# A change to a kernel

A Trainium2 kernel in raw Bass. Each change is traced through the code before it is run; then its result is given, and at the end why.

## The inputs

From the reference program:

~~~python
kernel_name = 'mk_metaformer_d4_conv_nchw256_r4_406051'
~~~

The reference program's inputs, by name, type and shape:

~~~text
x: float32 [8, 64, 16, 16]
L0_conv_Wq: float32 [64, 64]
L0_conv_bq: float32 [64]
L0_conv_Wk: float32 [64, 64]
L0_conv_bk: float32 [64]
L0_conv_Wv: float32 [128, 64]
L0_conv_bv: float32 [128]
L0_conv_Wf: float32 [64, 64]
L0_conv_bf: float32 [64]
L0_conv_bn_gamma: float32 [64]
L0_conv_bn_beta: float32 [64]
L0_conv_bn_mean: float32 [64]
L0_conv_bn_var: float32 [64]
L0_ffn_router_w: float32 [8, 64]
L0_ffn_w1: float32 [8, 64, 64]
L0_ffn_b1: float32 [8, 64]
L0_ffn_w2: float32 [8, 64, 64]
L0_ffn_b2: float32 [8, 64]
L1_conv_qkv_w: float32 [192, 64]
L1_conv_qkv_b: float32 [192]
L1_conv_fc_w: float32 [4, 4]
L1_conv_fc_b: float32 [4]
L1_conv_ln_g: float32 [16]
L1_conv_ln_b: float32 [16]
L1_conv_proj_w: float32 [64, 64]
L1_conv_proj_b: float32 [64]
L1_ffn_gate_w: float32 [64, 16]
L1_ffn_gate_b: float32 [16]
L1_ffn_w1: float32 [16, 64, 128]
L1_ffn_w2: float32 [16, 64, 128]
L1_ffn_w3: float32 [16, 128, 64]
L2_conv_phi_w: float32 [24, 256]
L2_conv_phi_b: float32 [24]
L2_conv_rms_w: float32 [256]
L2_conv_alpha_pre: float32 [1]
L2_conv_alpha_post: float32 [1]
L2_conv_alpha_res: float32 [1]
L2_conv_conv_w: float32 [64, 64, 3, 3]
L2_conv_conv_b: float32 [64]
L2_ffn_router_w: float32 [8, 64]
L2_ffn_w1: float32 [8, 64, 64]
L2_ffn_b1: float32 [8, 64]
L2_ffn_w2: float32 [8, 64, 64]
L2_ffn_b2: float32 [8, 64]
L3_conv_codebook: float32 [256, 64]
L3_ffn_gate_w: float32 [64, 8]
L3_ffn_gate_b: float32 [8]
L3_ffn_W1: float32 [8, 64, 128]
L3_ffn_b1: float32 [8, 128]
L3_ffn_W2: float32 [8, 128, 64]
L3_ffn_b2: float32 [8, 64]
~~~

## The kernel

This version passes the check below. Parts that the changes do not touch are left out, as marked.

~~~python
import concourse.bass as bass
from concourse import mybir
from contextlib import ExitStack
B, C, H, W = 8, 64, 16, 16
P = 128
NT = B * H * W // P
HALF = NT // 2
NPIX = H * W
DILS = (1, 2, 4, 8)
PADX = 8
CODES = 256
EPS_C, EPS_T = 1e-6, 1e-5
MOE = [dict(E=8, D2=64, act="gelu", skip=True, norm=True, swiglu=False),
       dict(E=16, D2=128, act="silu", skip=False, norm=True, swiglu=True),
       dict(E=8, D2=64, act="gelu", skip=True, norm=True, swiglu=False),
       dict(E=8, D2=128, act="gelu", skip=False, norm=False, swiglu=False)]
PACKS = {
    "c0": [("wqkv", P, 256), ("xT", P, NT * C), ("bqkv", P, 256), ("ident", P, P), ("headmask", P, 128),
           ("headmean", P, P), ("blockmask", P, 16)],
    "c1": [("xR", P, NT * C), ("wf", P, 64), ("bf", P, 64), ("bng", P, 64), ("bnb", P, 64),
           ("bnm", P, 64), ("bnv", P, 64)],
    "r": [("rw0", P, 8), ("rw1", P, 16), ("rw2", P, 8), ("rw3", P, 8), ("gb1", P, 16), ("gb3", P, 8),
# ... lines 23 to 30 left out
    "m2": [("w1_2", P, 512), ("w2_2", P, 256)],
    "m3": [("w1_3", P, 1024), ("w2_3", P, 512)],
}
STAGED = ("m0", "m1", "m2", "m3")
WSCALE = 64.0
CSCALE = 16.0
SPLIT = [("c0", "wqkv"), ("r", "rw0"), ("m0", "w1_0"), ("m0", "w2_0"), ("l1", "qkvw"), ("r", "rw1"), ("m1", "w1_1"),
         ("m1", "wu_1"), ("m1", "w2_1"), ("l2", "convw"), ("r", "rw2"), ("m2", "w1_2"), ("m2", "w2_2"), ("l2", "cbT"),
         ("r", "rw3"), ("m3", "w1_3"), ("m3", "w2_3")]
WIDE = ["w1_1", "wu_1", "w2_1", "convw", "w1_3"]
HALF_PACK = [("identh", P, P), ("rowshift", P, 3 * P), ("sel0", 16, 4 * P), ("sel1", 32, 16 * P), ("sel3", 16, 8 * P)]
def pack_columns(spec):
    at, where = 0, {}
    for name, rows, cols in spec:
        where[name] = (at, rows, cols)
        at += cols
    return where, at
def metaformer(nc: bass.Bass, dram, codebook, out):
    fp32, fp16, i32, u32 = mybir.dt.float32, mybir.dt.float16, mybir.dt.int32, mybir.dt.uint32
    ALU = mybir.AluOpType
    ACT = mybir.ActivationFunctionType
    AX = mybir.AxisListType.X
    ctx = ExitStack()
    with ctx:
        def sb(name, shape, dt=fp32):
            return ctx.enter_context(nc.sbuf_tensor(name, shape, dt))
        def sem(name):
            return ctx.enter_context(nc.semaphore(name))
        packs, K = {}, {}
# ... lines 60 to 74 left out
        WH, WL = {}, {}
# ... lines 76 to 79 left out
        res = sb("res", [P, NT, C])
# ... lines 81 to 86 left out
        veps = sb("veps", [P, 64])
        rstd = sb("rstd", [P, 64])
        seed = sb("seed", [P, 64], i32)
        qkv = kvx_mem[:, 0:NT * 256].rearrange("p (t c) -> p t c", c=256)
        big = sb("big", [P, 2 * 2304])
# ... lines 92 to 127 left out
        phis = sb("phis", [64, 24])
        co = sb("co", [P, 24])
        hx = sb("hx", [P, 24])
        rs4 = sb("rs4", [P, 4])
        sc = sb("sc", [P, 8])
        cbs = sb("cbs", [P, 64])
        cb2 = big[:, 0:CODES]
        code_norm = sb("code_norm", [1, 2, CODES], fp16)
        minus = sb("minus", [1, P], fp16)
        nd = kvx_mem[:, 0:NT * CODES].rearrange("p (a c) -> p a c", a=NT)
        mx8 = sb("mx8", [P, NT, 8])
        ix8 = sb("ix8", [P, NT, 8], u32)
        zz = sb("zz", [P, NT])
        zq = kvx_mem[:, NT * CODES:NT * (CODES + C)].rearrange("p (t c) -> p t c", c=C)
        rl = sb("rl", [P, NT, 16])
        rp = sb("rp", [P, NT, 16])
# ... lines 144 to 147 left out
        c2 = sb("c2", [P, NT, 32], fp16)
        cT = sb("cT", [32, NT * P], fp16)
        b2s = sb("b2s", [16, 2, 64], fp16)
        b2f = sb("b2f", [16, 64])
        DEPTH = 8
        HIGH_LAG, LOW_LAG, LAG = 2, 3, 5
        ring = DEPTH * 512
        g = kvx_mem[:, 0:ring].rearrange("p (a c) -> p a c", a=DEPTH)
        gw = kvx_mem[:, ring:2 * ring].rearrange("p (a c) -> p a c", a=DEPTH)
        gh = kvx_mem[:, 2 * ring:5 * ring // 2].bitcast(fp16).rearrange("p (a c) -> p a c", a=DEPTH)
        gl = kvx_mem[:, 5 * ring // 2:3 * ring].bitcast(fp16).rearrange("p (a c) -> p a c", a=DEPTH)
        u = big[:, 0:ring].rearrange("p (a c) -> p a c", a=DEPTH)
        bank = [ctx.enter_context(nc.psum_tensor(f"bank{i}", [P, 512], fp32)) for i in range(8)]
        loaded = {pk: sem("loaded_" + pk) for pk in packs}
        S = {n: sem(n) for n in (
            "vec_step src_ready high_ready low_ready halves_T chan_act chan_vec wide_scaled wide_high wsplit_high wsplit "
            "consts_set qkv_out qkv_in sq_ready qk_normed q_T q_chan kv_out kv_sq "
            "norm_begun kvn_out heads_ready gate_out gmax_ready gexp_ready gated wf_in wf_out "
            "logits_out sub_ready exp_ready comb_ready comb_T comb_act comb_vec b2_ready "
            "h_out act_out branch_in cb_out weighted unit_high unit_low_vec unit_low_pool second_out acc_in "
            "qk_pool qk_pool_used values_summed pv_pool kv1_out kv1_in shift_out shift_in att_sub att_exp stk_ready mix_set mix_out pb_out pbias_in "
            "cent_ready fsq_ready proj_out "
            "pads_set stack_T stack_act xsum_ready pool_out phis_ready poolT_in co_out cz_ready "
            "ce_ready conv_out cb_sq norm_out norm_set zz_ready dot_out nd_ready max_ready idx_ready gathered0 gathered1 gathered2 gathered3 stored").split()}
        block = ctx.enter_context(nc.Block())
        chunks = 4
        SPL = ["ln0", "ln1", "ln2", "stk", "fln", "ln3", "ln4", "ln5", "ln6", "ln7"]
        TRN = [x for x in SPL if x != "ln4"]
        units = [m["E"] * m["D2"] // P for m in MOE]
        first_unit = [chunks * sum(units[:m]) for m in range(4)]
        def tiles(h, i, k):
            return slice(2 * i + h, 2 * (i + k) + h - 1, 2)
        def low_on_pool(m, k):
            return MOE[m]["swiglu"] or k % 2 == 1
        def lows(m, k, pool):
            before = sum(low_on_pool(a, b) == pool for a in range(m) for b in range(chunks * units[a]))
            return before + sum(low_on_pool(m, b) == pool for b in range(k + 1))
        AFTER_MOE = ("ln2", "ln4", "ln6")
        TAP_ROWS = (1, 0, 2)
        BY_VECTOR = ((0, 0), (1, 0), (2, 0), (2, 1))
        BY_POOL = [(a, i) for a in range(3) for i in range(4) if (a, i) not in BY_VECTOR]
        def logit_products(engine, buffer, r, i):
            for s in range(3):
                x0 = PADX + (s - 1) * DILS[i]
                last = engine.tensor_tensor(buffer.rearrange("p (x s c) -> p x s c", s=3, c=16)[:, :, s, :],
                                            q1[:, :, 16 * i:16 * i + 16],
                                            kvx[:, r, x0:x0 + NT, 0, 16 * i:16 * i + 16], ALU.mult)
            return last
        def value_products(engine, buffer, i):
            pv = buffer.rearrange("p (x c t) -> p x c t", c=16, t=9)
            for t in range(9):
                r, s = t // 3, t % 3
                x0 = PADX + (s - 1) * DILS[i]
                last = engine.tensor_tensor(
                    pv[:, :, :, t].rearrange("p x (h c) -> p x h c", h=2),
                    le[:, :, i, :, t].unsqueeze(3).broadcast_to([P, NT, 2, 8]),
                    kvx[:, r, x0:x0 + NT, 1, 16 * i:16 * i + 16].rearrange("p x (h c) -> p x h c", h=2), ALU.mult)
            return last
        value_buffers = (big[:, 0:2304], big[:, 2304:4608], pool_prod[:, :], big[:, 0:2304])
        @block.sync
        def _(sp):
            for pk in ("c0", "r", "m1", "l2", "m3"):
                sp.dma_start(packs[pk], dram[pk]).then_inc(loaded[pk], 16)
            for c in range(chunks):
                sp.wait_ge(S["acc_in"], 3 * chunks + c + 1)
                t = slice(4 * c, 4 * c + 4)
                sp.dma_start(out[:, t, :], res[:, t, :]).then_inc(S["stored"], 16)
            sp.wait_ge(S["stored"], 16 * chunks)
        @block.gpsimd
        def _(pool):
            nc.gpsimd.memset(ones[:, :], 1.0).then_inc(S["consts_set"], 1)
            nc.gpsimd.memset(zrow[:, :], 0.0).then_inc(S["consts_set"], 1)
            nc.gpsimd.memset(probe[:, :], 0.0).then_inc(S["consts_set"], 1)
            nc.gpsimd.memset(minus[:, :], -WSCALE / 2).then_inc(S["consts_set"], 1)
            narrow = [name for _, name in SPLIT if name not in WIDE]
            for pk, name in SPLIT:
# ... lines 224 to 229 left out
                if name in WIDE:
                    pool.wait_ge(S["wide_high"], WIDE.index(name) + 1)
                else:
                    n = narrow.index(name)
# ... lines 234 to 240 left out
            def unit_lows(m):
                for k in range(chunks * units[m]):
                    if low_on_pool(m, k):
                        n = first_unit[m] + k
                        pool.wait_ge(S["unit_high"], n + 1)
                        nc.gpsimd.tensor_tensor(gl[:, n % DEPTH, :], gw[:, n % DEPTH, :], gh[:, n % DEPTH, :],
                                                ALU.subtract).then_inc(S["unit_low_pool"], 1)
            unit_lows(0)
            pool.wait_ge(S["second_out"], chunks * units[0])
            for x in (0, PADX + NT):
                nc.gpsimd.memset(kvx[:, :, x:x + PADX, :, :].rearrange("p r x a c -> p r (x a c)"), 0.0)\
# ... lines 252 to 267 left out
            unit_lows(1)
            nc.gpsimd.tensor_tensor(cb2, K["cbT"], K["cbT"], ALU.mult).then_inc(S["cb_sq"], 1)
            unit_lows(2)
            for x in range(NT):
# ... lines 272 to 278 left out
        def _(act):
            for pk in ("c1", "half", "m0", "l1", "m2"):
                act.dma_start(packs[pk], dram[pk]).then_inc(loaded[pk], 16)
            def high(name, c, src=xn):
                act.wait_ge(S["src_ready"], chunks * SPL.index(name) + c + 1)
                nc.scalar.activation(xt[:, 4 * c:4 * c + 4, 0, :], src[:, 4 * c:4 * c + 4, :], ACT.Copy)\
                    .then_inc(S["high_ready"], 1)
            def split(name):
                src = {"stk": stk, "fln": fx}.get(name, xn)
                for c in range(2 if name in AFTER_MOE else 0, chunks):
                    high(name, c, src)
                if name in TRN:
                    act.wait_ge(S["halves_T"], 2 * TRN.index(name) + 1)
                    nc.scalar.activation(xs[:, 0:1024], bank[6][:, :].bitcast(fp16), ACT.Copy)\
                        .then_inc(S["chan_act"], 1)
            def load_table(function):
                act.wait_ge(S["consts_set"], 3)
                nc.scalar.activation(probe[:, 1:2], probe[:, 0:1], function)
            def moe(m):
                cfg = MOE[m]
                E = cfg["E"]
                act.wait_ge(S["sub_ready"], m + 1)
                nc.scalar.activation(rp[:, :, 0:E], rl[:, :, 0:E], ACT.Exp).then_inc(S["exp_ready"], 1)
                load_table(ACT.Silu if cfg["swiglu"] else ACT.Gelu)
                act.wait_ge(S["comb_T"], 2 * m + 1)
                nc.scalar.activation(cT[0:2 * E, 0:1024], bank[4][0:2 * E, :].bitcast(fp16), ACT.Copy)\
                    .then_inc(S["comb_act"], 1)
                N = chunks * units[m]
                for k in range(N + LAG + 1):
                    n = first_unit[m] + k
                    if k == N + 3 and m < 3:
                        high(f"ln{2 * m + 2}", 0)
                        high(f"ln{2 * m + 2}", 1)
                    if k < N:
                        act.wait_ge(S["h_out"], n + 1)
                        if n >= DEPTH:
                            act.wait_ge(S["second_out"], n - DEPTH + 1)
                        if cfg["swiglu"]:
                            nc.scalar.activation(g[:, n % DEPTH, :], bank[k % 2][:, :], ACT.Silu, scale=1 / WSCALE)\
                                .then_inc(S["act_out"], 1)
                        else:
                            nc.scalar.activation(g[:, n % DEPTH, :], bank[k % 4][:, :], ACT.Gelu,
                                                 bias=K[f"b1_{m}"][:, k % units[m]:k % units[m] + 1],
                                                 scale=1 / WSCALE).then_inc(S["act_out"], 1)
                    if HIGH_LAG <= k < N + HIGH_LAG:
                        n -= HIGH_LAG
                        act.wait_ge(S["weighted"], n + 1)
                        nc.scalar.activation(gh[:, n % DEPTH, :], gw[:, n % DEPTH, :], ACT.Copy)\
                            .then_inc(S["unit_high"], 1)
            def wide_high(n):
                act.wait_ge(S["wide_scaled"], n + 1)
                nc.scalar.activation(WH[WIDE[n]], K[WIDE[n]], ACT.Copy).then_inc(S["wide_high"], 1)
            split("ln0")
            act.wait_ge(S["qkv_in"], 8)
            nc.scalar.activation(big[:, 0:2048].rearrange("p (t c) -> p t c", c=P), qkv[:, :, 0:P], ACT.Square)\
                .then_inc(S["sq_ready"], 1)
            wide_high(0)
            wide_high(1)
            for j in range(2):
                act.wait_ge(S["q_T"], j + 1)
                nc.scalar.activation(qC[:, 4 * j:4 * j + 4, :], bank[6 + j][:, :], ACT.Copy)\
                    .then_inc(S["q_chan"], 1)
            wide_high(2)
            wide_high(3)
            wide_high(4)
            act.wait_ge(S["gmax_ready"], 1)
            for j in range(4):
                nc.scalar.activation(eg[:, j, :], bank[2 + j // 2][:, 256 * (j % 2):256 * (j % 2) + 256], ACT.Exp,
                                     bias=small[:, 4 + j:5 + j], scale=1.0 / 128,
                                     accum_out=small[:, 8 + j:9 + j]).then_inc(S["gexp_ready"], 1)
            split("ln1")
            act.wait_ge(loaded["r"], 16)
            act.wait_ge(S["wsplit"], len(SPLIT))
            moe(0)
            load_table(ACT.Exp)
            split("ln2")
            for n in range(8):
                i, r = n // 2, 2 * (n % 2)
                act.wait_ge(S["shift_out"], n + 1)
                for kv in range(2):
                    nc.scalar.activation(kvx[:, r, PADX:PADX + NT, kv, 16 * i:16 * i + 16],
                                         bank[n][:, :].rearrange("p (x a c) -> p x a c", a=2, c=16)[:, :, kv, :],
                                         ACT.Copy).then_inc(S["shift_in"], 1)
            act.wait_ge(S["att_sub"], 1)
            nc.scalar.activation(le[:, :, :, :, :], lg[:, :, :, :, :], ACT.Exp, scale=8 ** -0.5)\
                .then_inc(S["att_exp"], 1)
            split("stk")
            act.wait_ge(S["cent_ready"], 1)
            nc.scalar.activation(fq[:, :, :], fx[:, :, :], ACT.Square).then_inc(S["fsq_ready"], 1)
            split("fln")
# ... lines 369 to 393 left out
        def _(dve):
            V = nc.vector
            steps = [0]
            def seq(ins):
                steps[0] += 1
                ins.then_inc(S["vec_step"], 1)
                dve.wait_ge(S["vec_step"], steps[0])
            def bc(ap, n):
                return ap.unsqueeze(len(ap.shape)).broadcast_to(list(ap.shape) + [n])
            def row(ap, n):
                return ap.unsqueeze(1).broadcast_to([ap.shape[0], n] + list(ap.shape[1:]))
            def guess(dst, src, n):
                bits = seed[:, 0:n]
                seq(V.tensor_scalar(bits, src.bitcast(i32), 1, None, ALU.arith_shift_right))
                return V.tensor_scalar(dst.bitcast(i32), bits, -1.0, float(0x5F3759DF), ALU.mult, ALU.add)
            def rsqrt(dst, src, n):
                seq(guess(dst, src, n))
                bits = seed[:, 0:n]
                tmp = bits.bitcast(fp32)
                for _ in range(3):
                    seq(V.scalar_tensor_tensor(tmp, dst, -0.5, dst, ALU.mult, ALU.mult))
                    seq(V.tensor_tensor(tmp, tmp, src, ALU.mult))
                    seq(V.scalar_tensor_tensor(dst, tmp, 1.5, dst, ALU.add, ALU.mult))
            def low(name, c, src=xn):
                t = slice(4 * c, 4 * c + 4)
                dve.wait_ge(S["high_ready"], chunks * SPL.index(name) + c + 1)
                V.tensor_tensor(xt[:, t, 1, :], src[:, t, :], xt[:, t, 0, :], ALU.subtract)\
                    .then_inc(S["low_ready"], 1)
            def split(name):
                src = {"stk": stk, "fln": fx}.get(name, xn)
                for c in range(2 if name in AFTER_MOE else 0, chunks):
                    low(name, c, src)
                if name in TRN:
                    dve.wait_ge(S["halves_T"], 2 * TRN.index(name) + 2)
                    V.tensor_copy(xs[:, 1024:2048], bank[7][:, :].bitcast(fp16)).then_inc(S["chan_vec"], 1)
            def stats(src, x0, x1, eps, signal=False):
                for x in range(x0, x1):
                    last = V.bn_stats(bst[:, x, :], src[:, x, :])
                    if x == x0 and signal:
                        last.then_inc(S["norm_begun"], 1)
                seq(last)
                for x in range(x0, x1):
                    last = V.bn_aggr(mv[:, x, :], bst[:, x, :])
                seq(last)
                seq(V.tensor_scalar_add(veps[:, x0:x1], mv[:, x0:x1, 1], eps))
            def normed(src, x0, x1):
                seq(V.tensor_tensor(xn[:, x0:x1, :], src[:, x0:x1, :], bc(mv[:, x0:x1, 0], C), ALU.subtract))
                for x in range(x0, x1, 4):
                    V.tensor_tensor(xn[:, x:x + 4, :], xn[:, x:x + 4, :], bc(rstd[:, x:x + 4], C), ALU.mult)\
                        .then_inc(S["src_ready"], 1)
            def ln(s, src, eps):
                x0 = 8 if f"ln{s}" in AFTER_MOE else 0
                stats(src, x0, NT, eps, signal=True)
                rsqrt(rstd[:, x0:NT], veps[:, x0:NT], NT - x0)
                normed(src, x0, NT)
                dve.wait_ge(S["src_ready"], chunks * SPL.index(f"ln{s}") + chunks)
                split(f"ln{s}")
            def routing(m):
                cfg = MOE[m]
                E = cfg["E"]
                L, Pb, Kk, O1, O2 = (a[:, :, 0:E] for a in (rl, rp, rk, o1, o2))
                mxl, sm, m1, m2, r1, den = (a[:, :] for a in rm)
                rank = row(K["rank8" if E == 8 else "rank16"], NT)
                dve.wait_ge(S["logits_out"], m + 1)
                src = bank[5][:, 0:NT * E].rearrange("p (t e) -> p t e", e=E)
                if f"gb{m}" in K:
                    seq(V.scalar_tensor_tensor(L, src, 1 / WSCALE, row(K[f"gb{m}"], NT), ALU.mult, ALU.add))
                else:
                    seq(V.tensor_scalar_mul(L, src, 1 / WSCALE))
                seq(V.tensor_reduce(mxl, L, AX, ALU.max))
                V.tensor_tensor(L, L, bc(mxl, E), ALU.subtract).then_inc(S["sub_ready"], 1)
                if cfg["skip"]:
                    V.tensor_tensor(base[:, :, :], res[:, :, :], xn[:, :, :], ALU.add)
                dve.wait_ge(S["exp_ready"], m + 1)
                seq(V.tensor_reduce(sm, Pb, AX, ALU.add))
                seq(V.reciprocal(sm, sm))
                seq(V.tensor_tensor(Pb, Pb, bc(sm, E), ALU.mult))
                seq(V.tensor_reduce(m1, Pb, AX, ALU.max))
                seq(V.tensor_tensor(Kk, Pb, bc(m1, E), ALU.is_equal))
                seq(V.tensor_tensor(Kk, Kk, rank, ALU.mult))
                seq(V.tensor_reduce(r1, Kk, AX, ALU.max))
                seq(V.tensor_tensor(O1, Kk, bc(r1, E), ALU.is_equal))
                seq(V.scalar_tensor_tensor(L, O1, -2.0, Pb, ALU.mult, ALU.add))
                seq(V.tensor_reduce(m2, L, AX, ALU.max))
                seq(V.tensor_tensor(Kk, L, bc(m2, E), ALU.is_equal))
                seq(V.tensor_tensor(Kk, Kk, rank, ALU.mult))
                seq(V.tensor_reduce(r1, Kk, AX, ALU.max))
                seq(V.tensor_tensor(O2, Kk, bc(r1, E), ALU.is_equal))
                seq(V.tensor_tensor(O1, O1, O2, ALU.add))
                if cfg["norm"]:
                    seq(V.tensor_tensor(den, m1, m2, ALU.add))
                    if m != 1:
                        seq(V.tensor_scalar_max(den, den, 1e-12))
                    seq(V.reciprocal(den, den))
                    seq(V.tensor_tensor(Pb, Pb, bc(den, E), ALU.mult))
                seq(V.tensor_tensor(Pb, Pb, O1, ALU.mult))
                hi, lo = c2[:, :, 0:E], c2[:, :, E:2 * E]
                seq(V.tensor_scalar_mul(hi, Pb, CSCALE))
                V.scalar_tensor_tensor(lo, Pb, CSCALE, hi, ALU.mult, ALU.subtract).then_inc(S["comb_ready"], 1)
                if f"b2_{m}" in K:
                    seq(V.tensor_scalar_mul(b2s[:, 0, :], K[f"b2_{m}"], WSCALE))
                    V.scalar_tensor_tensor(b2s[:, 1, :], K[f"b2_{m}"], WSCALE, b2s[:, 0, :], ALU.mult, ALU.subtract)\
                        .then_inc(S["b2_ready"], 1)
                dve.wait_ge(S["comb_T"], 2 * m + 2)
                V.tensor_copy(cT[0:2 * E, 1024:2048], bank[5][0:2 * E, :].bitcast(fp16)).then_inc(S["comb_vec"], 1)
            def moe(m):
                cfg = MOE[m]
                routing(m)
                U = units[m]
                N = chunks * U
                for k in range(N + LAG + 1):
                    n = first_unit[m] + k
                    if k < N:
                        dve.wait_ge(S["act_out"], n + 1)
                        src = g[:, n % DEPTH, :]
                        if cfg["swiglu"]:
                            V.tensor_tensor(u[:, n % DEPTH, :], src, bank[2 + k % 2][:, :], ALU.mult)\
                                .then_inc(S["branch_in"], 1)
                            dve.wait_ge(S["branch_in"], k + 1)
                            src = u[:, n % DEPTH, :]
                        dve.wait_ge(S["cb_out"], n + 1)
                        V.tensor_tensor(gw[:, n % DEPTH, :], src, bank[4 + k % 2][:, :], ALU.mult)\
                            .then_inc(S["weighted"], 1)
                    if LOW_LAG <= k < N + LOW_LAG and not low_on_pool(m, k - LOW_LAG):
                        n -= LOW_LAG
                        dve.wait_ge(S["unit_high"], n + 1)
                        V.tensor_tensor(gl[:, n % DEPTH, :], gw[:, n % DEPTH, :], gh[:, n % DEPTH, :],
                                        ALU.subtract).then_inc(S["unit_low_vec"], 1)
                    if k == N and m < 3:
                        rsqrt(rstd[:, 0:8], veps[:, 0:8], 8)
                        normed(res, 0, 8)
                    if k == N + LAG and m < 3:
                        low(f"ln{2 * m + 2}", 0)
                        low(f"ln{2 * m + 2}", 1)
                    if k == LAG + 2 * U + 1 and m < 3:
                        dve.wait_ge(S["acc_in"], m * chunks + 2)
                        stats(res, 0, 8, EPS_C)
                    if k > LAG and (k - LAG) % U == 0:
                        c = (k - LAG) // U - 1
                        dve.wait_ge(S["second_out"], first_unit[m] + U * (c + 1))
                        src = base if cfg["skip"] else res
                        t = slice(4 * c, 4 * c + 4)
                        acc = bank[6 + c % 2][:, 0:256].rearrange("p (t c) -> p t c", c=C)
                        V.scalar_tensor_tensor(res[:, t, :], acc, 1 / (WSCALE * CSCALE), src[:, t, :],
                                               ALU.mult, ALU.add).then_inc(S["acc_in"], 1)
                dve.wait_ge(S["acc_in"], (m + 1) * chunks)
            dve.wait_ge(loaded["c0"], 16)
            ln(0, K["xT"].rearrange("p (t c) -> p t c", c=C), EPS_C)
            dve.wait_ge(loaded["c1"], 16)
            seq(V.tensor_scalar_add(small[:, :], K["bnv"], 1e-5))
            rsqrt(bns[:, :], small[:, :], 64)
            seq(V.tensor_tensor(bns[:, :], bns[:, :], K["bng"], ALU.mult))
# ... lines 546 to 719 left out
            M = hx[:, 8:24].rearrange("p (a b) -> p a b", b=4)
            MT = hx[:, 8:24].rearrange("p (a b) -> p b a", b=4)
# ... lines 722 to 759 left out
            normed(res, 0, NT)
            dve.wait_ge(S["src_ready"], chunks * SPL.index("ln7") + chunks)
            split("ln7")
            moe(3)
        @block.tensor
        def _(pe):
            T = nc.tensor
            ident = K["ident"]
            def transposed(name):
                for j in range(2):
                    if name in AFTER_MOE:
                        pe.wait_ge(S["acc_in"], chunks * AFTER_MOE.index(name) + 3 + j)
                    for x in range(8):
                        if x % 4 == 0:
                            pe.wait_ge(S["low_ready"], chunks * SPL.index(name) + 2 * j + x // 4 + 1)
                        mm = T.transpose(bank[6 + j][:, :].bitcast(fp16)[:, P * x:P * x + P],
                                         xt[:, 8 * j + x, :, :].rearrange("p a c -> p (a c)"), K["identh"])
                    mm.then_inc(S["halves_T"], 1)
            def chan_ready(name):
                pe.wait_ge(S["chan_act"], TRN.index(name) + 1)
                pe.wait_ge(S["chan_vec"], TRN.index(name) + 1)
            def project(dst, x, name):
                T.matmul(dst, xs[:, P * x:P * x + P], WH[name], start=True, stop=False)
                return T.matmul(dst, xs[:, P * x:P * x + P], WL[name], start=False, stop=True)
            def keep_warm(n, unused=7):
                for _ in range(n):
                    T.matmul(bank[unused][:, :], xs[:, 0:P], xs[:, 0:512], start=True, stop=True)
            def warm_for_norm(s, n):
                pe.wait_ge(S["norm_begun"], s + 1)
                keep_warm(n, unused=2)
            def split_weights(name):
                pe.wait_ge(S["wsplit"], [b for _, b in SPLIT].index(name) + 1)
            def moe(m):
                cfg = MOE[m]
                E, U = cfg["E"], units[m]
                sel = K["sel1" if m == 1 else "sel3" if m == 3 else "sel0"]
                N = chunks * U
                n0 = first_unit[m]
                ahead = 0 if cfg["swiglu"] else 1
                def first(k):
                    n, c, un = n0 + k, k // U, k % U
                    hb = 2 if cfg["swiglu"] else 4
                    if k >= hb:
                        pe.wait_ge(S["act_out"], n - hb + 1)
                    if cfg["swiglu"] and k >= 2:
                        pe.wait_ge(S["branch_in"], k - 1)
                    x = xs[:, 512 * c:512 * c + 512]
                    names = [(f"w1_{m}", bank[k % hb])] + ([("wu_1", bank[2 + k % 2])] if cfg["swiglu"] else [])
                    for name, dst in names:
                        T.matmul(dst[:, :], WH[name][:, P * un:P * un + P], x, start=True, stop=False)
                        mm = T.matmul(dst[:, :], WL[name][:, P * un:P * un + P], x, start=False, stop=True)
                    mm.then_inc(S["h_out"], 1)
                def spread(k):
                    n, c, un = n0 + k, k // U, k % U
                    if k >= 2:
                        pe.wait_ge(S["weighted"], n - 1)
                    T.matmul(bank[4 + k % 2][:, :], sel[:, P * un:P * un + P], cT[0:2 * E, 512 * c:512 * c + 512],
                             start=True, stop=True).then_inc(S["cb_out"], 1)
                def second(k):
                    n, c, un = n0 + k, k // U, k % U
                    out_bank = bank[6 + c % 2]
                    if un == 0:
                        if m * chunks + c >= 2:
                            pe.wait_ge(S["acc_in"], m * chunks + c - 1)
                        if not cfg["swiglu"]:
                            for t in range(4):
                                for b in range(2):
                                    T.matmul(out_bank[:, 64 * t:64 * t + 64],
                                             cT[0:2 * E, 512 * c + P * t:512 * c + P * t + P], b2s[:, b, :],
                                             start=(t == 0 and b == 0), stop=False, skip_group_check=True)
                    pe.wait_ge(S["unit_high"], n + 1)
                    for part, a in ((gh, 0), (gl, 1)):
                        if a == 1:
                            on_pool = low_on_pool(m, k)
                            pe.wait_ge(S["unit_low_pool" if on_pool else "unit_low_vec"], lows(m, k, on_pool))
                        for t in range(4):
                            for b, w in ((0, WH), (1, WL)):
                                mm = T.matmul(out_bank[:, 64 * t:64 * t + 64],
                                              part[:, n % DEPTH, P * t:P * t + P],
                                              w[f"w2_{m}"][:, 64 * un:64 * un + 64],
                                              start=(cfg["swiglu"] and un == 0 and t == 0 and a == 0 and b == 0),
                                              stop=(un == U - 1 and a == 1), skip_group_check=True)
                    mm.then_inc(S["second_out"], 1)
                chan_ready(f"ln{2 * m + 1}")
                split_weights(f"w2_{m}")
                for x in range(NT):
                    mm = project(bank[5][:, E * x:E * x + E], x, f"rw{m}")
                mm.then_inc(S["logits_out"], 1)
                first(0)
                first(1)
                keep_warm(20)
                pe.wait_ge(S["comb_ready"], m + 1)
                for j in range(2):
                    for x in range(8):
                        mm = T.transpose(bank[4 + j][0:2 * E, :].bitcast(fp16)[:, P * x:P * x + P],
                                         c2[:, 8 * j + x, 0:2 * E], K["identh"])
                    mm.then_inc(S["comb_T"], 1)
                keep_warm(6)
                pe.wait_ge(S["comb_act"], m + 1)
                pe.wait_ge(S["comb_vec"], m + 1)
                if not cfg["swiglu"]:
                    pe.wait_ge(S["b2_ready"], [1, 0, 2, 3][m])
                for k in range(N + LAG):
                    if 2 <= k + ahead < N:
                        first(k + ahead)
                    if k < N:
                        spread(k)
                    if k >= LAG:
                        second(k - LAG)
            pe.wait_ge(loaded["half"], 16)
            transposed("ln0")
            chan_ready("ln0")
            split_weights("wqkv")
            for n in range(8):
                if n >= 4:
                    pe.wait_ge(S["qkv_in"], n - 3)
                for e in range(2):
                    mm = project(bank[n % 4][:, 256 * e:256 * e + 256], 2 * n + e, "wqkv")
                mm.then_inc(S["qkv_out"], 1)
            keep_warm(22, unused=5)
            pe.wait_ge(S["qk_normed"], 1)
            for i in range(HALF):
                mm = T.transpose(bank[6 + i // 4][:, P * (i % 4):P * (i % 4) + P],
                                 q1[:, 2 * i:2 * i + 2, :], ident)
                if i % 4 == 3:
                    mm.then_inc(S["q_T"], 1)
            pe.wait_ge(S["qk_normed"], 2)
            for h in range(2):
                for j in range(4):
                    for e in range(2):
                        tt = 2 * (2 * j + e) + h
                        mm = T.matmul(bank[4][64 * h:64 * h + 64, P * j:P * j + P], qkv[:, tt, 64:128],
                                      qkv[:, tt, 128:256], start=(j == 0 and e == 0), stop=(j == 3 and e == 1),
                                      skip_group_check=True)
            mm.then_inc(S["kv_out"], 1)
            pe.wait_ge(S["kv_sq"], 1)
            T.matmul(bank[5][:, 0:64], K["headmean"], kvs[:, :], start=True, stop=True).then_inc(S["kvn_out"], 1)
            pe.wait_ge(S["q_chan"], 2)
            keep_warm(12, unused=7)
            pe.wait_ge(S["heads_ready"], 1)
            for bd, b0 in ((bdg, 2), (bdc, 0)):
                for j in range(4):
                    mm = T.matmul(bank[b0 + j // 2][:, 256 * (j % 2):256 * (j % 2) + 256], bd[:, j, :, :].rearrange("p a c -> p (a c)"),
                                  qC[:, 2 * j:2 * j + 2, :], start=True, stop=True)
            mm.then_inc(S["gate_out"], 1)
            keep_warm(12, unused=7)
            pe.wait_ge(S["gated"], 4)
            pe.wait_ge(S["wf_in"], 1)
            pe.wait_ge(S["consts_set"], 1)
            for h in range(2):
                q = slice(64 * h, 64 * h + 64)
                for j in range(2):
# ... lines 912 to 914 left out
                    for x in range(8):
                        mm = T.matmul(bank[2 * h + j][q, 64 * x:64 * x + 64],
                                      qkg[q, :, :].rearrange("p j (y x) -> p (j y) x", x=W)[:, :, 8 * j + x],
                                      wfs[q, :], start=False, stop=True, skip_group_check=True)
            mm.then_inc(S["wf_out"], 1)
            warm_for_norm(1, 20)
            transposed("ln1")
# ... lines 922 to 1014 left out
def kernel(**inputs):
# ... lines 1016 to 1031 left out
    for name, src in (("bf", "bf"), ("bng", "bn_gamma"), ("bnb", "bn_beta"), ("bnm", "bn_mean"), ("bnv", "bn_var")):
# ... lines 1033 to 1058 left out
    parts["lng"] = np.tile(v["L1_conv_ln_g"], 8)[:, None]
    parts["lnb"] = np.broadcast_to(np.tile(v["L1_conv_ln_b"], 8)[:, None], (P, P))
# ... lines 1061 to 1069 left out
    parts["cbT"] = two(v["L3_conv_codebook"].T)
    parts["halfones"] = np.concatenate([np.ones((64, P), np.float32), np.zeros((64, P), np.float32)])
    parts["blockmask"] = (np.arange(P)[:, None] // 8 == np.arange(16)[None, :]).astype(np.float32)
    parts["identh"] = np.eye(P)
    parts["rowshift"] = np.concatenate([(b[:, None] == b[None, :]) & (y[:, None] == y[None, :] + r)
                                        for r in (-1, 0, 1)], axis=1)
    for name, E, per, size in (("sel0", 8, 2, 1.0), ("sel1", 16, 1, 1 / WSCALE), ("sel3", 8, 1, 1.0)):
        expert = np.arange(E // per * P) // (P // per)
        parts[name] = (np.tile(np.arange(E), 2)[:, None] == expert[None, :]) * size
    def pack(spec, dtype):
        where, width = pack_columns(spec)
        a = np.zeros((P, width), dtype)
        for name, (at, rows, cols) in where.items():
            a[0:rows, at:at + cols] = parts[name].astype(dtype) if dtype != np.float32 else parts[name]
        return a
# ... lines 1085 to 1090 left out
    for name, a in arrays.items():
        dram[name[3:]] = nc.dram_tensor(name, a.shape, mybir.dt.from_np(a.dtype), kind="ExternalInput").ap()
    codebook = dram.pop("codebook")
    out = nc.dram_tensor("out_tokens", (P, NT, C), mybir.dt.float32, kind="ExternalOutput").ap()
# ... lines 1095 to 1099 left out
~~~

## The check

Each version is built for the chip and then run in the instruction-level simulator with its race detector on. The run must end, and the outputs must be finite and agree with the reference within bounds. A version can fail by a data race, a semaphore race, a deadlock, NaN or inf, wrong values, a read of memory that it has not written, or a refusal by the build. The simulator fills memory that was never written with NaN and refuses most reads of bytes that still belong to an earlier tile.

## Change 1, to the kernel above

~~~diff
--- before.py
+++ after.py
@@ -34,11 +34,12 @@
 STAGED = ("m0", "m1", "m2", "m3")
 WSCALE = 64.0
 CSCALE = 16.0
+SPREAD = [0, 2, 3]
 SPLIT = [("c0", "wqkv"), ("r", "rw0"), ("m0", "w1_0"), ("m0", "w2_0"), ("l1", "qkvw"), ("r", "rw1"), ("m1", "w1_1"),
          ("m1", "wu_1"), ("m1", "w2_1"), ("l2", "convw"), ("r", "rw2"), ("m2", "w1_2"), ("m2", "w2_2"), ("l2", "cbT"),
          ("r", "rw3"), ("m3", "w1_3"), ("m3", "w2_3")]
 WIDE = ["w1_1", "wu_1", "w2_1", "convw", "w1_3"]
-HALF_PACK = [("identh", P, P), ("rowshift", P, 3 * P), ("sel0", 16, 4 * P), ("sel1", 32, 16 * P), ("sel3", 16, 8 * P)]
+HALF_PACK = [("identh", P, P), ("rowshift", P, 3 * P), ("sel0", 16, 4 * P), ("sel3", 16, 8 * P)]
 def pack_columns(spec):
     at, where = 0, {}
     for name, rows, cols in spec:
@@ -131,7 +132,7 @@
         rs4 = sb("rs4", [P, 4])
         sc = sb("sc", [P, 8])
         cbs = sb("cbs", [P, 64])
-        cb2 = big[:, 0:CODES]
+        cb2 = big[:, 1024:1024 + CODES]
         code_norm = sb("code_norm", [1, 2, CODES], fp16)
         minus = sb("minus", [1, P], fp16)
         nd = kvx_mem[:, 0:NT * CODES].rearrange("p (a c) -> p a c", a=NT)
@@ -156,7 +157,7 @@
         gw = kvx_mem[:, ring:2 * ring].rearrange("p (a c) -> p a c", a=DEPTH)
         gh = kvx_mem[:, 2 * ring:5 * ring // 2].bitcast(fp16).rearrange("p (a c) -> p a c", a=DEPTH)
         gl = kvx_mem[:, 5 * ring // 2:3 * ring].bitcast(fp16).rearrange("p (a c) -> p a c", a=DEPTH)
-        u = big[:, 0:ring].rearrange("p (a c) -> p a c", a=DEPTH)
+        weighed = big[:, 0:512].rearrange("p (a t c) -> p a t c", a=2, t=4)
         bank = [ctx.enter_context(nc.psum_tensor(f"bank{i}", [P, 512], fp32)) for i in range(8)]
         loaded = {pk: sem("loaded_" + pk) for pk in packs}
         S = {n: sem(n) for n in (
@@ -164,7 +165,7 @@
             "consts_set qkv_out qkv_in sq_ready qk_normed q_T q_chan kv_out kv_sq "
             "norm_begun kvn_out heads_ready gate_out gmax_ready gexp_ready gated wf_in wf_out "
             "logits_out sub_ready exp_ready comb_ready comb_T comb_act comb_vec b2_ready "
-            "h_out act_out branch_in cb_out weighted unit_high unit_low_vec unit_low_pool second_out acc_in "
+            "h_out act_out cb_out weighted scaled_out out_in unit_high unit_low_vec unit_low_pool second_out acc_in "
             "qk_pool qk_pool_used values_summed pv_pool kv1_out kv1_in shift_out shift_in att_sub att_exp stk_ready mix_set mix_out pb_out pbias_in "
             "cent_ready fsq_ready proj_out "
             "pads_set stack_T stack_act xsum_ready pool_out phis_ready poolT_in co_out cz_ready "
@@ -177,6 +178,8 @@
         first_unit = [chunks * sum(units[:m]) for m in range(4)]
         def tiles(h, i, k):
             return slice(2 * i + h, 2 * (i + k) + h - 1, 2)
+        def spreads(m):
+            return chunks * sum(units[a] for a in SPREAD if a < m)
         def low_on_pool(m, k):
             return MOE[m]["swiglu"] or k % 2 == 1
         def lows(m, k, pool):
@@ -209,7 +212,7 @@
             for pk in ("c0", "r", "m1", "l2", "m3"):
                 sp.dma_start(packs[pk], dram[pk]).then_inc(loaded[pk], 16)
             for c in range(chunks):
-                sp.wait_ge(S["acc_in"], 3 * chunks + c + 1)
+                sp.wait_ge(S["acc_in"], SPREAD.index(3) * chunks + c + 1)
                 t = slice(4 * c, 4 * c + 4)
                 sp.dma_start(out[:, t, :], res[:, t, :]).then_inc(S["stored"], 16)
             sp.wait_ge(S["stored"], 16 * chunks)
@@ -300,9 +303,10 @@
                 act.wait_ge(S["sub_ready"], m + 1)
                 nc.scalar.activation(rp[:, :, 0:E], rl[:, :, 0:E], ACT.Exp).then_inc(S["exp_ready"], 1)
                 load_table(ACT.Silu if cfg["swiglu"] else ACT.Gelu)
-                act.wait_ge(S["comb_T"], 2 * m + 1)
-                nc.scalar.activation(cT[0:2 * E, 0:1024], bank[4][0:2 * E, :].bitcast(fp16), ACT.Copy)\
-                    .then_inc(S["comb_act"], 1)
+                if m in SPREAD:
+                    act.wait_ge(S["comb_T"], 2 * SPREAD.index(m) + 1)
+                    nc.scalar.activation(cT[0:2 * E, 0:1024], bank[4][0:2 * E, :].bitcast(fp16), ACT.Copy)\
+                        .then_inc(S["comb_act"], 1)
                 N = chunks * units[m]
                 for k in range(N + LAG + 1):
                     n = first_unit[m] + k
@@ -487,6 +491,8 @@
                     seq(V.reciprocal(den, den))
                     seq(V.tensor_tensor(Pb, Pb, bc(den, E), ALU.mult))
                 seq(V.tensor_tensor(Pb, Pb, O1, ALU.mult))
+                if m not in SPREAD:
+                    return
                 hi, lo = c2[:, :, 0:E], c2[:, :, E:2 * E]
                 seq(V.tensor_scalar_mul(hi, Pb, CSCALE))
                 V.scalar_tensor_tensor(lo, Pb, CSCALE, hi, ALU.mult, ALU.subtract).then_inc(S["comb_ready"], 1)
@@ -494,24 +500,22 @@
                     seq(V.tensor_scalar_mul(b2s[:, 0, :], K[f"b2_{m}"], WSCALE))
                     V.scalar_tensor_tensor(b2s[:, 1, :], K[f"b2_{m}"], WSCALE, b2s[:, 0, :], ALU.mult, ALU.subtract)\
                         .then_inc(S["b2_ready"], 1)
-                dve.wait_ge(S["comb_T"], 2 * m + 2)
+                dve.wait_ge(S["comb_T"], 2 * SPREAD.index(m) + 2)
                 V.tensor_copy(cT[0:2 * E, 1024:2048], bank[5][0:2 * E, :].bitcast(fp16)).then_inc(S["comb_vec"], 1)
             def moe(m):
                 cfg = MOE[m]
                 routing(m)
                 U = units[m]
                 N = chunks * U
+                if cfg["swiglu"]:
+                    gated_units(m)
+                    return
                 for k in range(N + LAG + 1):
                     n = first_unit[m] + k
                     if k < N:
                         dve.wait_ge(S["act_out"], n + 1)
                         src = g[:, n % DEPTH, :]
-                        if cfg["swiglu"]:
-                            V.tensor_tensor(u[:, n % DEPTH, :], src, bank[2 + k % 2][:, :], ALU.mult)\
-                                .then_inc(S["branch_in"], 1)
-                            dve.wait_ge(S["branch_in"], k + 1)
-                            src = u[:, n % DEPTH, :]
-                        dve.wait_ge(S["cb_out"], n + 1)
+                        dve.wait_ge(S["cb_out"], spreads(m) + k + 1)
                         V.tensor_tensor(gw[:, n % DEPTH, :], src, bank[4 + k % 2][:, :], ALU.mult)\
                             .then_inc(S["weighted"], 1)
                     if LOW_LAG <= k < N + LOW_LAG and not low_on_pool(m, k - LOW_LAG):
@@ -526,7 +530,7 @@
                         low(f"ln{2 * m + 2}", 0)
                         low(f"ln{2 * m + 2}", 1)
                     if k == LAG + 2 * U + 1 and m < 3:
-                        dve.wait_ge(S["acc_in"], m * chunks + 2)
+                        dve.wait_ge(S["acc_in"], SPREAD.index(m) * chunks + 2)
                         stats(res, 0, 8, EPS_C)
                     if k > LAG and (k - LAG) % U == 0:
                         c = (k - LAG) // U - 1
@@ -536,7 +540,36 @@
                         acc = bank[6 + c % 2][:, 0:256].rearrange("p (t c) -> p t c", c=C)
                         V.scalar_tensor_tensor(res[:, t, :], acc, 1 / (WSCALE * CSCALE), src[:, t, :],
                                                ALU.mult, ALU.add).then_inc(S["acc_in"], 1)
-                dve.wait_ge(S["acc_in"], (m + 1) * chunks)
+                dve.wait_ge(S["acc_in"], (SPREAD.index(m) + 1) * chunks)
+            def gated_units(m):
+                U, N, n0 = units[m], chunks * units[m], first_unit[m]
+                for k in range(N + LAG + 1):
+                    if k < N:
+                        dve.wait_ge(S["act_out"], n0 + k + 1)
+                        V.scalar_tensor_tensor(gw[:, (n0 + k) % DEPTH, :], g[:, (n0 + k) % DEPTH, :], CSCALE / WSCALE,
+                                               bank[2 + k % 2][:, :], ALU.mult, ALU.mult).then_inc(S["weighted"], 1)
+                    j = k - LAG - 1
+                    if j >= 0:
+                        t = slice(4 * (j // U), 4 * (j // U) + 4)
+                        dve.wait_ge(S["out_in"], j + 1)
+                        add = V.tensor_tensor(res[:, t, :], res[:, t, :], weighed[:, j % 2, :, :], ALU.add)
+                        seq(add)
+                    j = k - LAG
+                    if 0 <= j < N:
+                        c, e = j // U, j % U
+                        dve.wait_ge(S["second_out"], n0 + j + 1)
+                        V.scalar_tensor_tensor(weighed[:, j % 2, :, :],
+                                               bank[4 + j % 4][:, 0:256].rearrange("p (t c) -> p t c", c=C),
+                                               1 / (WSCALE * CSCALE), bc(rp[:, 4 * c:4 * c + 4, e], C),
+                                               ALU.mult, ALU.mult).then_inc(S["out_in"], 1)
+                    if k == LAG + 2 * U + 1:
+                        stats(res, 0, 8, EPS_C)
+                    if k == N:
+                        rsqrt(rstd[:, 0:8], veps[:, 0:8], 8)
+                        normed(res, 0, 8)
+                    if k == N + LAG:
+                        low(f"ln{2 * m + 2}", 0)
+                        low(f"ln{2 * m + 2}", 1)
             dve.wait_ge(loaded["c0"], 16)
             ln(0, K["xT"].rearrange("p (t c) -> p t c", c=C), EPS_C)
             dve.wait_ge(loaded["c1"], 16)
@@ -768,7 +801,7 @@
             def transposed(name):
                 for j in range(2):
                     if name in AFTER_MOE:
-                        pe.wait_ge(S["acc_in"], chunks * AFTER_MOE.index(name) + 3 + j)
+                        pe.wait_ge(S["acc_in"], chunks * SPREAD.index(AFTER_MOE.index(name)) + 3 + j)
                     for x in range(8):
                         if x % 4 == 0:
                             pe.wait_ge(S["low_ready"], chunks * SPL.index(name) + 2 * j + x // 4 + 1)
@@ -792,7 +825,7 @@
             def moe(m):
                 cfg = MOE[m]
                 E, U = cfg["E"], units[m]
-                sel = K["sel1" if m == 1 else "sel3" if m == 3 else "sel0"]
+                sel = K["sel3" if m == 3 else "sel0"]
                 N = chunks * U
                 n0 = first_unit[m]
                 ahead = 0 if cfg["swiglu"] else 1
@@ -802,7 +835,7 @@
                     if k >= hb:
                         pe.wait_ge(S["act_out"], n - hb + 1)
                     if cfg["swiglu"] and k >= 2:
-                        pe.wait_ge(S["branch_in"], k - 1)
+                        pe.wait_ge(S["weighted"], n - 1)
                     x = xs[:, 512 * c:512 * c + 512]
                     names = [(f"w1_{m}", bank[k % hb])] + ([("wu_1", bank[2 + k % 2])] if cfg["swiglu"] else [])
                     for name, dst in names:
@@ -817,16 +850,17 @@
                              start=True, stop=True).then_inc(S["cb_out"], 1)
                 def second(k):
                     n, c, un = n0 + k, k // U, k % U
-                    out_bank = bank[6 + c % 2]
-                    if un == 0:
-                        if m * chunks + c >= 2:
-                            pe.wait_ge(S["acc_in"], m * chunks + c - 1)
-                        if not cfg["swiglu"]:
-                            for t in range(4):
-                                for b in range(2):
-                                    T.matmul(out_bank[:, 64 * t:64 * t + 64],
-                                             cT[0:2 * E, 512 * c + P * t:512 * c + P * t + P], b2s[:, b, :],
-                                             start=(t == 0 and b == 0), stop=False, skip_group_check=True)
+                    out_bank = bank[4 + k % 4 if cfg["swiglu"] else 6 + c % 2]
+                    if cfg["swiglu"] and k >= 4:
+                        pe.wait_ge(S["out_in"], k - 3)
+                    if un == 0 and not cfg["swiglu"]:
+                        if SPREAD.index(m) * chunks + c >= 2:
+                            pe.wait_ge(S["acc_in"], SPREAD.index(m) * chunks + c - 1)
+                        for t in range(4):
+                            for b in range(2):
+                                T.matmul(out_bank[:, 64 * t:64 * t + 64],
+                                         cT[0:2 * E, 512 * c + P * t:512 * c + P * t + P], b2s[:, b, :],
+                                         start=(t == 0 and b == 0), stop=False, skip_group_check=True)
                     pe.wait_ge(S["unit_high"], n + 1)
                     for part, a in ((gh, 0), (gl, 1)):
                         if a == 1:
@@ -837,8 +871,9 @@
                                 mm = T.matmul(out_bank[:, 64 * t:64 * t + 64],
                                               part[:, n % DEPTH, P * t:P * t + P],
                                               w[f"w2_{m}"][:, 64 * un:64 * un + 64],
-                                              start=(cfg["swiglu"] and un == 0 and t == 0 and a == 0 and b == 0),
-                                              stop=(un == U - 1 and a == 1), skip_group_check=True)
+                                              start=(cfg["swiglu"] and t == 0 and a == 0 and b == 0),
+                                              stop=(a == 1 and (cfg["swiglu"] or un == U - 1)),
+                                              skip_group_check=True)
                     mm.then_inc(S["second_out"], 1)
                 chan_ready(f"ln{2 * m + 1}")
                 split_weights(f"w2_{m}")
@@ -848,21 +883,21 @@
                 first(0)
                 first(1)
                 keep_warm(20)
-                pe.wait_ge(S["comb_ready"], m + 1)
-                for j in range(2):
-                    for x in range(8):
-                        mm = T.transpose(bank[4 + j][0:2 * E, :].bitcast(fp16)[:, P * x:P * x + P],
-                                         c2[:, 8 * j + x, 0:2 * E], K["identh"])
-                    mm.then_inc(S["comb_T"], 1)
-                keep_warm(6)
-                pe.wait_ge(S["comb_act"], m + 1)
-                pe.wait_ge(S["comb_vec"], m + 1)
-                if not cfg["swiglu"]:
-                    pe.wait_ge(S["b2_ready"], [1, 0, 2, 3][m])
+                if m in SPREAD:
+                    pe.wait_ge(S["comb_ready"], SPREAD.index(m) + 1)
+                    for j in range(2):
+                        for x in range(8):
+                            mm = T.transpose(bank[4 + j][0:2 * E, :].bitcast(fp16)[:, P * x:P * x + P],
+                                             c2[:, 8 * j + x, 0:2 * E], K["identh"])
+                        mm.then_inc(S["comb_T"], 1)
+                    keep_warm(6)
+                    pe.wait_ge(S["comb_act"], SPREAD.index(m) + 1)
+                    pe.wait_ge(S["comb_vec"], SPREAD.index(m) + 1)
+                    pe.wait_ge(S["b2_ready"], SPREAD.index(m) + 1)
                 for k in range(N + LAG):
                     if 2 <= k + ahead < N:
                         first(k + ahead)
-                    if k < N:
+                    if k < N and m in SPREAD:
                         spread(k)
                     if k >= LAG:
                         second(k - LAG)
@@ -1073,7 +1108,7 @@
     parts["identh"] = np.eye(P)
     parts["rowshift"] = np.concatenate([(b[:, None] == b[None, :]) & (y[:, None] == y[None, :] + r)
                                         for r in (-1, 0, 1)], axis=1)
-    for name, E, per, size in (("sel0", 8, 2, 1.0), ("sel1", 16, 1, 1 / WSCALE), ("sel3", 8, 1, 1.0)):
+    for name, E, per, size in (("sel0", 8, 2, 1.0), ("sel3", 8, 1, 1.0)):
         expert = np.arange(E // per * P) // (P // per)
         parts[name] = (np.tile(np.arange(E), 2)[:, None] == expert[None, :]) * size
     def pack(spec, dtype):
~~~

### Trace

1. Hunks in order.
- `SPREAD = [0, 2, 3]` is new; `sel1` leaves `HALF_PACK` and `parts`.
- `cb2` moves to `big[:, 1024:1280]`; `u` (4096 columns of `big`) gives way to `weighed`, `big[:, 0:512]` as [P,2,4,64].
- `branch_in` goes; `scaled_out` and `out_in` come.
- `spreads(m)` is new. Waits on `acc_in`, `comb_T`, `comb_ready`, `comb_act`, `comb_vec`, `b2_ready` and `cb_out` are renumbered by `SPREAD`.
- ACT copies `cT`, and DVE makes `c2`, only for m in `SPREAD`.
- `gated_units(m)` takes MoE 1 on DVE: `gw`, `weighed`, `res`, then the early norm.
- PE: `first` waits on `weighted`; `second` uses banks 4..7 for MoE 1 with an `out_in` wait; the start/stop flags change; transposes and `spread` are skipped for m=1.

2. Constants. Units are 4, 16, 4, 8, so N is 16, 64, 16, 32 and `first_unit` is 0, 16, 80, 96. `spreads` gives 0 for m=0, 16 for m=2 and 32 for m=3. `cb_out` rises by 16, 16, 32, which matches `spreads(m) + k + 1` at first and last k.

3. Do the renumbered waits match their increments? `acc_in` rises 4 each in m=0, 2, 3, to 12. The output waits are 8+c+1 = 9..12. DVE waits 4, 8, 12 at the ends. `comb_T` rises by 2 per spread MoE: m=2 has ACT waiting 3 and DVE 4, m=3 has 5 and 6. `b2_ready` is 1, 2, 3, as the old list [1,0,2,3] gave for these MoEs. For `transposed("ln6")`, `SPREAD.index(2)` is 1, so the waits are 7 and 8, the last two chunks of m=2. All are reached.

4. Does `SPREAD.index(AFTER_MOE.index(name))` raise for ln4? `SPREAD.index(1)` would be a ValueError. `TRN` excludes ln4, and `split` touches the transposed banks only for names in `TRN`; a `transposed("ln4")` call would also upset the `halves_T` counts. The PE code for ln4 is in left-out lines.

5. Scaling. `g` is silu(h). Banks 2/3 hold 64·up. The factor `CSCALE / WSCALE` makes `gw` 16·silu·up. `w2` carries 64 (the old path had the same final factor), so the bank holds 1024·y, and `1 / (WSCALE * CSCALE)` times `rp` gives weight·y. The old path had c·16 and `sel1` at 1/64: the same product. `rp` at the return is after `seq(V.tensor_tensor(Pb, Pb, O1, ALU.mult))`, complete and zero off the top two. With D2=128, unit e is expert e; column block P*t of chunk c is tile 4c+t, matching `rp[:, 4 * c:4 * c + 4, e]`. `skip` is False for m=1, so adding into `res` is right. Unweighted `gw` in fp16 would need silu·up near 4000 to overflow, unlikely after a norm.

6. Shapes and legality. `bc(rp[:, 4c:4c+4, e], C)` is [P,4,1] broadcast to [P,4,64], equal to the bank view and `weighed[:, j%2]`. There is one PSUM input per instruction in both new forms, within the PSUM page's limit of one PSUM tensor input for VectorE. The outputs to SBUF are ordinary.

7. DVE data order. The Trainium skill's VectorE page says the drain does not make a same-engine read after write safe, so each needs a wait. k=5: `second_out` ≥ 17, `weighed[0]` written, `out_in`=1. k=6: j=0, wait 1, add to `res` tiles 0..3 under `seq`; then unit 1 into `weighed[1]`. k=7: add 1, then unit 2 into `weighed[0]`, whose reader at k=6 completed under `seq`. Last: k=68 weighs 63, k=69 waits 64 and adds 63. Every RAW and WAR here has a wait.

8. Early norm. `stats` runs at k=38; unit 31, the last of tiles 0..7, was added at k=37, completed. k=38's own add is unit 32, tiles 8..11. k=64 runs `rsqrt` and `normed`, raising `src_ready`; ACT's `high` is at k=67, and DVE's `low` at k=69. ACT reaches k=67 needing `weighted` for unit 63 at k=65 and `src_ready` after that; DVE's k=64 wait is `second_out` for unit 59, not behind ACT's k=67. No cycle.

9. PE loop. At i=0..4 only `first` runs for i ≥ 2; at i=5, `second(0)` in bank 4. `second(4)` at i=9 reuses bank 4 and waits `out_in` ≥ 1, i.e. unit 0. DVE reaches this at k=5, needing `act_out` of unit 5, whose `first` was at i=5. Generally `second(k)` at i=k+5 needs DVE trip k+1. `second(63)` waits 60. `first(i)` waits `weighted` ≥ n-1, unit i-2, which last read bank 2+i%2: exact. DVE trip i-2 needs `second_out` of unit i-7, issued at i-2. ACT unit k needs `second_out` of k-8, issued at i=k-3. No circle.

10. Rings. `gw` slot n%8: ACT's `act_out` for n follows `second_out` of n-8, which followed both ACT's and Pool's reads of that slot. Removing the `cb_out` wait does not remove this chain.

11. Does bank 4..7 hold anything live at the first `second`? Bank 5 logits were read under `seq` in `routing`, before `weighted` and thus before `unit_high`; banks 6/7 halves are covered by `chan_ready`; `keep_warm` in bank 7 is PE's own. In each bank `start` at t=0, a=0, b=0 clears the whole bank's bits, so columns 64..255 overwrite on first touch and add later, as the PSUM page describes. b=1 and a=1 accumulate.

12. MoE 2's start: PE transposes into banks 4/5 wait `comb_ready` 2, issued by DVE after `out_in` 64 was seen. `rp` is rewritten by ACT after `sub_ready` 3, also later. The PE lines between MoE 1 and MoE 2 are left out; what orders their first bank use is not shown.

13. `cb2`: Pool squares after `unit_lows(1)`, while DVE still uses `big[:, 0:512]`. Columns 1024..1279 are disjoint from it; at the old offset they would have collided. Pool's earlier attention work is finished by then. Other views of `big` in the conv phase are in left-out lines. `scaled_out` is created and never used, harmless.

14. Weighing. The riskiest new access is DVE's read of bank 4+j%4 against `second(j+4)`, closed by `pe.wait_ge(S["out_in"], k - 3)`. No printed line yields a fault. The remaining doubt lies in the left-out users of `big` and banks 4..7 after MoE 1. The forecast is a pass.

Verdict before the run: it passes the check (chance of passing: 83 in 100).

### Result

The version passed the check.

## Why change 1 passed

A near version failed with a data race:

~~~text
RaceCondition: Single-core race (core 0)
WRITE(big) without proper synchronization with prior op WRITE(big) which is DVE instruction #703, but this WRITE is only synchronized with DVE instructions through #701.
Prior Instruction I-2642 : DVE TensorScalarPtr wait:S[second_out]>=75 out=[dt.float32@big_set:[[4608, 128], [1, 256]]] in=[dt.float32@bank6_set:[[512, 128], [1, 256]], 0.0009765625, dt.float32@rp_set+202:[[256, 128], [16, 4], [0, 64]]] op0=AluOpType.mult reverse0=False op1=AluOpType.mult reverse1=False apply_transpose=False is_tensor_scalar_addr=False is_scalar_tensor_tensor=True is_tensor_tensor_scan=False negate_second_output=False  update:S[out_in]++1
[cut]
~~~

From that version to this one:

~~~diff
--- before.py
+++ after.py
@@ -133,5 +133,5 @@
         sc = sb("sc", [P, 8])
         cbs = sb("cbs", [P, 64])
-        cb2 = big[:, 0:CODES]
+        cb2 = big[:, 1024:1024 + CODES]
         code_norm = sb("code_norm", [1, 2, CODES], fp16)
         minus = sb("minus", [1, P], fp16)
~~~

The tight place is Pool's `nc.gpsimd.tensor_tensor(cb2, K["cbT"], K["cbT"], ALU.mult)` after `unit_lows(1)`. Pool's last wait there is `unit_high` for unit 63, which orders it only after DVE's `weighted` for unit 63, in trip k=63. DVE afterwards still uses `weighed`, `big[:, 0:512]`: in that trip it adds unit 57 and weighs unit 58, and it goes on to the add of unit 63 in trip 69. `cb2 = big[:, 1024:1024 + CODES]` keeps Pool's columns 1024..1279 clear of these.

The near version differs only in `cb2 = big[:, 0:CODES]`, columns 0..255, the same as `weighed[:, 0]`. Its message gives a DVE write waiting `second_out` >= 75, from bank6, at `rp` offset 202. With `first_unit` 16 that is j=58: 16+58+1=75, bank 4+58%4=6, chunk 3, expert 10, 12*16+10=202. DVE #703 is thus the weighing of trip 63, likely with #701 as that trip's `weighted`. The later writer's line is cut, but the two versions differ only in the columns of `cb2`, and the one printed write through `cb2` is Pool's.

The deciding rule comes from the message: a write must be ordered after the prior write of the same bytes. In the kernel before the change, the old offset was safe because the last access to `u` was the read in the `weighted` instruction itself, which `unit_high` covers.

The trace in hindsight. The forecast was right. Step 13 decided it: columns 1024..1279 are disjoint from `big[:, 0:512]`, and the old offset would have collided. It did not give the order that is missing, which is that `unit_high` reaches only `weighted` of unit 63. Step 14 ranked the bank reuse, closed by `pe.wait_ge(S["out_in"], k - 3)`, above this overlap; the near run shows the overlap was the place that breaks. Steps 4, 12 and 13 rested partly on left-out lines: a call for ln4, the first bank use between MoE 1 and MoE 2, and other views of `big`. The result settles these for the simulator's check; behaviour on a chip was not run.

To carry over. When a change makes a scratch region in SBUF live past the instruction whose semaphore another engine's later write relied on, list every later access to that region and check that the other view has disjoint columns or a wait covering the last access.
